# A change to a kernel

A Trainium2 kernel in raw Bass. Each change is traced through the code before it is run; then its result is given, and at the end why.

## The inputs

The reference program's inputs, by name, type and shape:

~~~text
L0_attn_x: float32 [2, 2048, 512]
L0_attn_q_w: float32 [512, 512]
L0_attn_k_w: float32 [32, 512]
L0_attn_v_w: float32 [32, 512]
L0_attn_o_w: float32 [512, 512]
L0_ffn_router_logits: float32 [512, 8]
L0_ffn_gating_einsum: float32 [8, 2, 512, 512]
L0_ffn_linear: float32 [8, 512, 512]
L0_ffn_per_expert_scale: float32 [8]
L0_ffn_router_scale: float32 [512]
L1_attn_W_in: float32 [512, 1536]
L1_attn_b_in: float32 [1536]
L1_attn_W_out: float32 [512, 512]
L1_attn_b_out: float32 [512]
L1_attn_gamma: float32 [512]
L1_attn_beta: float32 [512]
L1_ffn_gate_w: float32 [1408, 512]
L1_ffn_up_w: float32 [1408, 512]
L1_ffn_down_w: float32 [512, 1408]
L1_ffn_gate_s: float32 [1408]
L1_ffn_up_s: float32 [1408]
L1_ffn_down_s: float32 [512]
~~~

## The kernel

This version passes the check below. Parts that the changes do not touch are left out, as marked.

~~~python
from contextlib import ExitStack
import concourse.bass as bass
from concourse import mybir
F32 = mybir.dt.float32
F32R = mybir.dt.float32r
I32 = mybir.dt.int32
U32 = mybir.dt.uint32
ALU = mybir.AluOpType
ACT = mybir.ActivationFunctionType
AX = mybir.AxisListType
P = 128
B, S, D = 2, 2048, 512
T = B * S
NT = T // P
DC = D // P
E, H = 8, 512
# ... lines 17 to 20 left out
HEADS, HD = 16, 32
INTER = 1408
IC = INTER // P
# ... lines 24 to 28 left out
class Memory:
# ... lines 30 to 33 left out
    def sb(self, name, shape, dt=F32):
        return self.ctx.enter_context(self.nc.sbuf_tensor(f"{self.stage}_{name}", shape, dt))
    def ps(self, name, shape, dt=F32):
        return self.ctx.enter_context(self.nc.psum_tensor(f"{self.stage}_{name}_ps", shape, dt))
    def sem(self, name):
        handle = self.nc.alloc_semaphore(f"{self.stage}_{name}_sem")
        self.sems_held.append(handle)
# ... lines 41 to 64 left out
def setup_stage(nc, const):
    with ExitStack() as ctx:
        mem = Memory(nc, ctx, "setup")
        filled, picked = mem.sem("filled"), mem.sem("picked")
        block = ctx.enter_context(nc.Block())
        @block.gpsimd
        def _(pool):
            pool.memset(const["ident"][:], 0.0).then_inc(filled, 1)
            pool.memset(const["before"][:], 1.0).then_inc(filled, 1)
            pool.memset(const["ones"][:], 1.0).then_inc(filled, 1)
# ... lines 75 to 81 left out
def routing_stage(nc, stage, const, x, scale, logits_w, expert_scale, w_experts, box, yn, plan):
    with ExitStack() as ctx:
        mem = Memory(nc, ctx, stage)
# ... lines 85 to 132 left out
        whi_rdy, neg_rdy, wlo_in, next_in = mem.sem("whi_rdy"), mem.sem("neg_rdy"), mem.sems("wlo_in", 2), mem.sem("next_in")
# ... lines 134 to 140 left out
        block = ctx.enter_context(nc.Block())
        def piece(buf, n):
            return buf[:, n * WPIECE:(n + 1) * WPIECE]
        @block.sync
        def _(sp):
            def load(t, k):
                sp.dma_start(xb[:, k, :], x[bass.ds(t * P, P), :]).then_inc(x_in[k], 16)
            for t in range(NX):
                load(t, t)
                sp.sem_inc(y_st[t], 16)
            sp.dma_start(wl[:], logits_w).then_inc(w_in, 16)
            sp.dma_start(rs[:], scale).then_inc(w_in, 16)
# ... lines 153 to 159 left out
            for n in range(2 * WPIECES):
                arrived = raw_in[n] if n < WPIECES else next_in
                sp.dma_start(piece(box["lo"], n).bitcast(F32), w_experts[n // WPIECES, :, n % WPIECES, :]).then_inc(arrived, 16)
# ... lines 163 to 166 left out
        def _(pool):
# ... lines 168 to 193 left out
            for n in range(WPIECES):
                pool.wait_ge(neg_rdy, n + 1)
                pool.dma_start(piece(box["lo"], n).bitcast(F32), box["raw"][:, n % 2, :], accum_op=ALU.add).then_inc(wlo_in[n % 2], 16)
# ... lines 197 to 199 left out
        def _(act):
# ... lines 201 to 203 left out
            def step(t, k, i, last):
# ... lines 205 to 207 left out
                act.activation(yT[:, k % 2, :], tr[:, k % 2, :], ACT.Copy).then_inc(yT_rdy, 1)
                if not (isinstance(t, int) and t == 0):
                    keep(t - 1, (k - 1) % 2)
            def keep(t, k):
                act.wait_ge(lgT_rdy, t + 1)
                act.activation(lgT[0:E, bass.ds(t, 1), :], lgT_ps[k].unsqueeze(1), ACT.Copy).then_inc(lgT_kept, 1)
# ... lines 214 to 219 left out
            act.activation(small["egap"][:], small["gap"][:], ACT.Exp).then_inc(egap_rdy, 1)
            for n in range(WPIECES):
                act.wait_ge(raw_in[n], 16)
                act.activation(piece(box["hi"], n), piece(box["lo"], n).bitcast(F32), ACT.Copy).then_inc(whi_rdy, 1)
# ... lines 224 to 226 left out
                act.activation(box["raw"][:, n % 2, :], piece(box["hi"], n).bitcast(F32), ACT.Copy, scale=-1.0).then_inc(neg_rdy, 1)
        @block.tensor
        def _(pe):
            pe.sem_inc(yT_rdy, 4)
            pe.sem_inc(lgT_kept, 2)
            pe.wait_ge(wr_rdy, DC)
            def turn(t, k):
                pe.wait_ge(y_rdy, t + 1)
                pe.wait_ge(yT_rdy, t + 3)
                for c in range(DC):
                    ins = pe.transpose(tr[:, k % 2, c * P:(c + 1) * P], yb[:, k % NX, c * P:(c + 1) * P], const["ident"][:])
                ins.then_inc(tr_rdy, 1)
# ... lines 239 to 277 left out
        def _(dve):
# ... lines 279 to 298 left out
            def step(t, k, i, last):
# ... lines 300 to 305 left out
                dve.reciprocal(rstd[:, bass.ds(t, 1)], sd[:, bass.ds(t, 1)]).then_inc(rstd_rdy, 1)
# ... lines 307 to 355 left out
            dve.tensor_copy(plan["slot"][:].rearrange("p k t -> p (k t)"), slotf[:])
# ... lines 357 to 393 left out
def expert_stage(nc, stage, const, yn, ys, w_experts, box, plan):
    with ExitStack() as ctx:
        mem = Memory(nc, ctx, stage)
        w_hi, w_lo, raw = box["hi"], box["lo"], box["raw"]
        AHEAD = 4
# ... lines 399 to 409 left out
        at = mem.ps("at", [P, 2, H])
# ... lines 411 to 416 left out
        block = ctx.enter_context(nc.Block())
# ... lines 418 to 420 left out
        def _(pool):
# ... lines 422 to 433 left out
            def refill(j, e):
                with pool.If(e > 0):
# ... lines 436 to 439 left out
                    for n in range(WPIECES):
                        pool.wait_ge(raw_in[n % 2], read * (16 * WPIECES // 2) + 16 * (n // 2 + 1))
                        part = bass.ds(off + n * WPIECE, WPIECE)
                        pool.tensor_tensor(w_hi[:, part], raw[:, n % 2, :], const["ones"][:, 0:1].to_broadcast([P, WPIECE]), ALU.mult).then_inc(hi_w, 1)
# ... lines 444 to 450 left out
            pool.sem_inc(w_rdy, WPIECES)
# ... lines 452 to 455 left out
            for n in range(WPIECES):
                part = slice((WPIECES + n) * WPIECE, (WPIECES + n + 1) * WPIECE)
                raw_part = w_lo[:, part].bitcast(F32)
                pool.tensor_tensor(w_hi[:, part], raw_part, const["ones"][:, 0:1].to_broadcast([P, WPIECE]), ALU.mult).then_inc(hi_next, 1)
# ... lines 460 to 471 left out
        def _(sp):
            sp.sem_inc(st[0], 16)
            sp.sem_inc(st[1], 16)
# ... lines 475 to 481 left out
        def _(pe):
            warm(pe, const, tr[:, 0, 0:P], 10)
            used = pe.value_load(plan["used"][0:1, 0:1], min_val=FULL, max_val=NTL)
            def where_used(j, matmuls, done):
                if isinstance(j, int) and j >= FULL:
                    with pe.If(used > j):
                        matmuls()
                    with pe.Else():
                        pe.sem_inc(done, 1)
# ... lines 491 to 531 left out
            pe.sem_inc(xlo_rdy, 2)
            pe.sem_inc(alo_rdy, 2)
            pe.sem_inc(ac_rdy, 1)
            pe.sem_inc(dn_rdy, 2)
# ... lines 536 to 556 left out
        def _(act):
            def x_part(j, k):
                act.wait_ge(tr_rdy, j + 1)
                act.activation(x_hi[:, k, :], tr[:, k, :], ACT.Copy).then_inc(xhi_rdy, 1)
# ... lines 561 to 563 left out
            def a_part(j, k):
                act.wait_ge(at_rdy, j + 1)
                act.activation(a_hi[:, k, :], at[:, k, :], ACT.Copy).then_inc(ahi_rdy, 1)
            def out(j, k, i):
                act.wait_ge(dn_rdy, j + 3)
                act.wait_ge(st[k], 16 * (i + 1))
                act.activation(ob[:, k, :], dn[:, k, :], ACT.Copy).then_inc(ob_rdy, 1)
# ... lines 571 to 587 left out
        def _(dve):
# ... lines 589 to 594 left out
            def a_part(j, k):
                dve.wait_ge(ahi_rdy, j + 1)
                dve.tensor_tensor(a_lo[:, k, :], at[:, k, :], a_hi[:, k, :].bitcast(F32), ALU.subtract).then_inc(alo_rdy, 1)
# ... lines 598 to 610 left out
class Front:
    def __init__(self, mem, const, x, nx, ny, joined=None, x_new=None, ng=2):
        self.const, self.x, self.nx, self.ny, self.joined, self.x_to, self.ng = const, x, nx, ny, joined, x_new, ng
# ... lines 614 to 643 left out
    def gather(self, pool, begin=0, end=NT):
        ys, plan = self.joined
        for t in range(begin, end):
            if t >= self.ng:
                pool.wait_ge(self.x_rdy, t - self.ng + 1)
            for k in range(TOPK):
                pool.indirect_dma_start(
                    self.gb[:, t % self.ng, k, :], None, ys, bass.IndirectOffsetOnAxis(ap=plan["slot"][:, k, t:t + 1], axis=0),
# ... lines 652 to 670 left out
    def normalise(self, dve, t, k, i, ky, ahead):
# ... lines 672 to 678 left out
        dve.reciprocal(self.rstd[:, k % 2:k % 2 + 1], self.sd[:, k % 2:k % 2 + 1]).then_inc(self.rstd_rdy, 1)
# ... lines 680 to 687 left out
    def free(self, pe):
        pe.sem_inc(self.lo_rdy, 2)
    def turn(self, pe, t, k, ky):
        pe.wait_ge(self.y_rdy, t + 1)
        pe.wait_ge(self.lo_rdy, t + 1)
        for c in range(DC):
            ins = pe.transpose(self.tr[:, k % 2, c * P:(c + 1) * P], self.yb[:, ky, c * P:(c + 1) * P], self.const["ident"][:])
        ins.then_inc(self.tr_rdy, 1)
    def hi(self, act, t, k, to):
        act.wait_ge(self.tr_rdy, t + 1)
        act.activation(to, self.tr[:, k % 2, :].rearrange("p (c m) -> p c m", c=DC), ACT.Copy).then_inc(self.hi_rdy, 1)
# ... lines 699 to 706 left out
def projection_stage(nc, stage, const, x, x_new, joined, q_w, k_w, v_w, q_parts, kst, v, spare):
    with ExitStack() as ctx:
        mem = Memory(nc, ctx, stage)
        ys, plan = joined
        NQ = HEADS * HD
        NG, QC = NT // GA, NQ // P
        NX, NGB, NY, NQB = 8, 6, 2, 4
        AHEAD = GA
# ... lines 715 to 723 left out
        wkv_hi, wkv_lo = mem.sb("wkv_hi", [P, DC, 4 * HD], F32R), mem.sb("wkv_lo", [P, DC, 4 * HD], F32R)
        q_hi, q_lo = mem.sb("q_hi", [P, NQB, QW], F32R), mem.sb("q_lo", [P, NQB, QW], F32R)
        vT = mem.sb("vT", [HD, QW])
        tr = mem.ps("tr", [P, 2, D])
        q_ps = mem.ps("q", [P, 2, QW])
        kv_ps = mem.ps("kv", [P, QW])
        v_ps = mem.ps("v", [P, GA, HD])
# ... lines 731 to 735 left out
        block = ctx.enter_context(nc.Block())
# ... lines 737 to 739 left out
        def _(sp):
            def load(t):
                sp.dma_start(xb[:, t % NX, :], x[bass.ds(t * P, P), :]).then_inc(x_in[t % NX], 16)
            def keep(t):
                sp.wait_ge(sm["x_rdy"], t + 1)
                sp.dma_start(x_new[bass.ds(t * P, P), :], xb[:, t % NX, :]).then_inc(x_st[t % NX], 16)
# ... lines 746 to 749 left out
            def query(s):
                g, m, k = s // QC, s % QC, s % NQB
                sp.wait_ge(sm["qlo_rdy"], s + 1)
                for n, part in enumerate((q_hi, q_lo)):
# ... lines 754 to 756 left out
            for n in range(3):
                sp.dma_start(raw_kv[:, :, n * HD:(n + 1) * HD], k_w).then_inc(sm["kv_in"], 16)
            sp.dma_start(raw_kv[:, :, 3 * HD:], v_w).then_inc(sm["kv_in"], 16)
# ... lines 760 to 765 left out
            for t in range(AHEAD + 3):
                keep(t)
            for s in range(NT):
                if s + AHEAD + 3 < NT:
                    keep(s + AHEAD + 3)
# ... lines 771 to 781 left out
        def _(pool):
            def gather(t):
                if t >= NGB:
                    pool.wait_ge(sm["x_rdy"], t - NGB + 1)
                for k in range(TOPK):
                    pool.indirect_dma_start(
                        gb[:, t % NGB, k, :], None, ys, bass.IndirectOffsetOnAxis(ap=plan["slot"][:, k, t:t + 1], axis=0),
# ... lines 789 to 791 left out
            pool.memset(kst[96:98, :].bitcast(F32), 1.0).then_inc(sm["ones_rdy"], 1)
# ... lines 793 to 796 left out
        def _(pe):
            def turn(t):
                pe.wait_ge(sm["y_rdy"], t + 1)
                if t >= 2:
                    pe.wait_ge(sm["lo_rdy"], t - 1)
                for c in range(DC):
                    ins = pe.transpose(tr[:, t % 2, c * P:(c + 1) * P], yb[:, t % NY, c * P:(c + 1) * P], const["ident"][:])
                ins.then_inc(sm["tr_rdy"], 1)
            def keys_values(g):
# ... lines 806 to 812 left out
                for c in range(DC):
                    for n, (a, b) in enumerate(products((wkv_hi[:, c, :], wkv_lo[:, c, :]), (y_hi[:, g2, c, :], y_lo[:, g2, c, :]))):
                        ins = pe.matmul(kv_ps[:], a, b, start=(c == 0 and n == 0), stop=(c == DC - 1 and n == 2))
                ins.then_inc(sm["kv_rdy"], 1)
            def query(s):
# ... lines 818 to 820 left out
                for c in range(DC):
# ... lines 822 to 824 left out
                    for n, (a, b) in enumerate(products(wq, (y_hi[:, g2, c, :], y_lo[:, g2, c, :]))):
                        ins = pe.matmul(q_ps[:, s % 2, :], a, b, start=(c == 0 and n == 0), stop=(c == DC - 1 and n == 2))
                ins.then_inc(sm["q_rdy"], 1)
            def values(g):
# ... lines 829 to 831 left out
                for j in range(GA):
                    ins = pe.transpose(v_ps[:, j, :], vT[:, j * P:(j + 1) * P], const["ident"][0:HD, 0:HD])
                ins.then_inc(sm["v_rdy"], 1)
            for t in range(AHEAD):
                turn(t)
            keys_values(0)
            for s in range(NT):
                if s + AHEAD < NT:
                    turn(s + AHEAD)
# ... lines 841 to 846 left out
        def _(act):
# ... lines 848 to 852 left out
            def normalise(t):
# ... lines 854 to 856 left out
                act.activation(yb[:, t % NY, :], xb[:, t % NX, :], ACT.Identity, bias=shift[:, t % 2:t % 2 + 1], scale=rs[:, t % 2:t % 2 + 1]).then_inc(sm["y_rdy"], 1)
            def high(t):
# ... lines 859 to 861 left out
                act.activation(tile_of(y_hi, t), tr[:, t % 2, :].rearrange("p (c m) -> p c m", c=DC), ACT.Copy).then_inc(sm["hi_rdy"], 1)
            def weights_kv():
                act.wait_ge(sm["kv_in"], 64)
                act.activation(wkv_hi[:], raw_kv, ACT.Copy).then_inc(sm["kvhi_rdy"], 1)
            def weights_q(c):
                act.wait_ge(w_in[c], 16)
                act.activation(wq_hi[:, c, :], raw_q[:, c, :], ACT.Copy).then_inc(sm["qwhi_rdy"], 1)
            def keys_values(g):
                act.wait_ge(sm["kv_rdy"], g + 1)
                act.activation(kst[0:3 * HD, g * QW:(g + 1) * QW], kv_ps[0:3 * HD, :], ACT.Copy).then_inc(sm["khi_rdy"], 1)
                if g:
                    act.wait_ge(sm["v_rdy"], g)
                act.activation(vT[:], kv_ps[3 * HD:, :], ACT.Copy).then_inc(sm["vT_rdy"], 1)
            def values(g):
                act.wait_ge(sm["v_rdy"], g + 1)
                act.activation(v[:, g * GA:(g + 1) * GA, :], v_ps[:], ACT.Copy).then_inc(sm["v_kept"], 1)
            def query(s):
# ... lines 879 to 882 left out
                act.activation(q_hi[:, k, :], q_ps[:, s % 2, :], ACT.Copy).then_inc(sm["qhi_rdy"], 1)
# ... lines 884 to 919 left out
        def _(dve):
# ... lines 921 to 932 left out
            def scales(t):
# ... lines 934 to 937 left out
                dve.reciprocal(rs[:, k:k + 1], sd[:, k:k + 1]).then_inc(sm["rs_rdy"], 1)
# ... lines 939 to 949 left out
            def keys(g):
                dve.wait_ge(sm["khi_rdy"], g + 1)
                kl = kst[HD:2 * HD, g * QW:(g + 1) * QW]
                dve.tensor_tensor(kl, kv_ps[HD:2 * HD, :], kl.bitcast(F32), ALU.subtract).then_inc(sm["klo_rdy"], 1)
# ... lines 954 to 969 left out
            scales(3)
            weights_q(0)
            low(1)
            weights_q(1)
            low(2)
            weights_q(2)
            low(3)
            weights_q(3)
            front(4)
            front(5)
            scales(4)
            front(6)
            scales(5)
            for s in range(NT):
                if s + AHEAD + 3 < NT:
                    front(s + AHEAD + 3)
                if s + AHEAD + 2 < NT:
                    scales(s + AHEAD + 2)
                if s + AHEAD < NT:
                    low(s + AHEAD)
                if s % QC == 1:
                    keys(s // QC)
                if s:
                    query(s - 1)
            query(NT - 1)
QT = S // P
# ... lines 996 to 1002 stand in the diff
HPAIRS = PAIRS // 2
QUADS = (1, 3, 5)
LAG_QUAD = 3
# ... lines 1006 to 1012 stand in the diff
        mem = Memory(nc, ctx, stage)
        qst = mem.sb("qst", [P, 2, HEADS, P], F32R)
        pt = mem.sb("pt", [P, RING, HALF * P])
        pairs = mem.sb("pairs", [P, HPAIRS, HALF * P])
        mx = mem.sb("mx", [P, HEADS, KBLOCKS])
        neg = mem.sb("neg", [P, HALF])
        msplit = mem.sb("msplit", [P, 2, HALF], F32R)
# ... lines 1020 to 1035 stand in the diff
        BATCHES = N * UNITS // BATCH
        PIECES_ALL = 2 * N * UNITS
# ... lines 1038 to 1043 stand in the diff
                for lag in (LAG_QUAD, LAG_SUM):
                    half, j = divmod(p - lag, HPAIRS)
                    if 0 <= half < HALVES and (j in QUADS if lag == LAG_QUAD else j > QUADS[-1]):
                        due.append((half, j))
            return due
        def sums_until(half, j):
            return half * SUMS + (QUADS.index(j | 1) + 1 if j <= QUADS[-1] else len(QUADS) + j - QUADS[-1])
        @block.sync
        def _(sp):
            def load(x):
                n, h = divmod(x, 2)
                k = n % 2
                for r, part in enumerate((0, 0, 1)):
                    src = q_parts[part, h * HALF * HD:(h + 1) * HALF * HD, n * P:(n + 1) * P].rearrange("(h d) q -> d h q", d=HD)
                    sp.dma_start(qst[r * HD:(r + 1) * HD, k, h * HALF:(h + 1) * HALF, :].bitcast(F32), src).then_inc(q_in[k][h], 16)
            def maxima(x):
                n, h = divmod(x, 2)
                sp.wait_ge(mT_kept, x + 1)
                for part in range(2):
                    row = KROWS + part
                    sp.dma_start(qst[row:row + 1, n % 2, h * HALF:(h + 1) * HALF, :].bitcast(F32),
                                 mT[part * HALF:(part + 1) * HALF, :]).then_inc(m_in[h], 16)
            for x in range(4):
                load(x)
            for c in range(DC):
                sp.dma_start(raw[:, c, :], o_w[:, c, :]).then_inc(w_in, 16)
            maxima(0)
            for x in range(HALVES):
                if x + 1 < HALVES:
                    maxima(x + 1)
                if x + 4 < HALVES:
                    sp.wait_ge(s_rdy, HPIECES * (x + 1))
# ... lines 1076 to 1084 stand in the diff
                kt, g = divmod(r, 2)
                if r == 0:
                    pe.wait_ge(m_in[h], n * 32 + 32)
# ... lines 1088 to 1094 stand in the diff
                n, h = divmod(half, 2)
# ... lines 1096 to 1124 stand in the diff
                else:
# ... lines 1126 to 1157 stand in the diff
            act.sem_inc(pair_rdy, RING // 2)
# ... lines 1159 to 1164 stand in the diff
                if g == 0:
# ... lines 1166 to 1172 stand in the diff
                pool.wait_ge(whi_rdy, c + 1)
                pool.tensor_tensor(w_lo[:, c, :], raw[:, c, :], w_hi[:, c, :].bitcast(F32), ALU.subtract)
            for p in range(N * PAIRS):
# ... lines 1176 to 1182 stand in the diff
                    pool.dma_start(pairs[:, j - 1, :], pairs[:, j, :], accum_op=ALU.add).then_inc(quad_in[QUADS.index(j)], 16)
        @block.vector
        def _(dve):
            dve.sem_inc(mT_rdy, 1)
            def maxi(a):
                half, r = divmod(a, HPIECES)
# ... lines 1189 to 1198 stand in the diff
                dve.wait_ge(neg_rdy, 2 * half + 2)
                dve.tensor_tensor(msplit[:, 1, :], neg[:], msplit[:, 0, :].bitcast(F32), ALU.subtract).then_inc(ms_rdy, 1)
            def keep(half):
                n, h = divmod(half, 2)
# ... lines 1203 to 1249 stand in the diff
        NX = 4
        a_hi = mem.sb("a_hi", [P, 2, D], F32R)
        a_lo = mem.sb("a_lo", [P, 2, D], F32R)
        xb = mem.sb("xb", [P, NX, D])
        ob = mem.sb("ob", [P, 2, D])
        pr = mem.ps("pr", [P, 2, D])
        x_in, st = mem.sems("x_in", NX), mem.sems("st", 2)
        hi_rdy, lo_rdy, pr_rdy, ob_rdy = (mem.sem(n) for n in ("hi_rdy", "lo_rdy", "pr_rdy", "ob_rdy"))
        block = ctx.enter_context(nc.Block())
        def rows(t):
            return attn[:, bass.ds(t, 1)].rearrange("p a h m -> p a (h m)")
        @block.sync
        def _(sp):
            def load(t, k):
                sp.dma_start(xb[:, k, :], x[bass.ds(t * P, P), :]).then_inc(x_in[k], 16)
            for k in range(2):
                sp.sem_inc(st[k], 16)
            for t in range(NX):
                load(t, t)
            def step(t, k, i, last):
                sp.wait_ge(ob_rdy, t + 3)
                sp.dma_start(x_new[bass.ds(t * P, P), :], ob[:, k % 2, :]).then_inc(st[k % 2], 16)
                if not last:
                    load(t + NX, k)
            looped(sp, NT, NX, step)
            for k in range(2):
                sp.wait_ge(st[k], 16 * (NT // 2 + 1))
        @block.scalar
        def _(act):
            act.sem_inc(pr_rdy, 2)
            def step(t, k, i, last):
                act.wait_ge(pr_rdy, t + 1)
                act.activation(a_hi[:, k % 2, :].unsqueeze(1), rows(t), ACT.Copy).then_inc(hi_rdy, 1)
# ... lines 1283 to 1298 left out
        def _(pe):
            pe.sem_inc(ob_rdy, 2)
            def step(t, k, i, last):
                pe.wait_ge(lo_rdy, t + 1)
                pe.wait_ge(ob_rdy, t + 1)
                for c in range(DC):
                    cut = slice(c * P, (c + 1) * P)
                    for n, (a, b) in enumerate(products((a_hi[:, k % 2, cut], a_lo[:, k % 2, cut]), (w_hi[:, c, :], w_lo[:, c, :]))):
# ... lines 1307 to 1311 left out
def ffn_stage(nc, stage, const, x, x_new, joined, w_gate, w_up, w_down, gate_s, up_s, down_s, x_out):
    with ExitStack() as ctx:
        mem = Memory(nc, ctx, stage)
# ... lines 1315 to 1322 left out
        HALVES = -(-IC // 2)
        rb, ob = mem.sb("rb", [P, GF, D]), mem.sb("ob", [P, GF, D])
        gs, us, ds_ = mem.sb("gs", [P, IC]), mem.sb("us", [P, IC]), mem.sb("ds", [P, D])
        diff, total, flag = mem.sb("diff", [P, 3 * HALVES]), mem.sb("total", [P, 1]), mem.sb("flag", [1, 1], I32)
        gu = mem.ps("gu", [P, 2, 2, FW])
        dn = mem.ps("dn", [P, GF, D])
# ... lines 1329 to 1333 left out
        gu_rdy, sg_rdy, h_rdy, hhi_rdy, hlo_rdy, dn_rdy, o_half, o_rdy = (
            mem.sem(n) for n in ("gu_rdy", "sg_rdy", "h_rdy", "hhi_rdy", "hlo_rdy", "dn_rdy", "o_half", "o_rdy"))
        block = ctx.enter_context(nc.Block())
        NG = NT // GF
        res = x_new if joined else x
        AHEAD = 3
# ... lines 1340 to 1354 left out
        def _(sp):
# ... lines 1356 to 1376 left out
            for g in range(NG):
                for j in range(GF):
                    sp.wait_ge(o_rdy, g * GF + (j + 1))
# ... lines 1380 to 1384 left out
                for j in range(GF):
                    sp.wait_ge(o_rdy, g * GF + (j + 3))
# ... lines 1387 to 1409 left out
        def _(pe):
            f.free(pe)
            pe.sem_inc(h_rdy, 2)
            pe.sem_inc(o_rdy, 2)
            pe.sem_inc(hlo_rdy, 2)
            def turn(g):
                for j in range(GF):
                    f.turn(pe, g * GF + j, j, j)
            def passes(a, b, low):
                return [(x, y) for x, y, is_low in zip(*zip(*products(a, b)), (False, True, False)) if low or not is_low]
            def up(g, g2, m, low):
                k = (g2 * IC + m) % 2
                pe.wait_ge(h_rdy, g * IC + (m + 1))
                for q, (hi, lo) in enumerate(((wg_hi, wg_lo), (wu_hi, wu_lo))):
                    for c in range(DC):
                        ab = passes((y_hi[:, g2, c, :], y_lo[:, g2, c, :]), (hi[:, m, c * P:(c + 1) * P], lo[:, m, c * P:(c + 1) * P]), low)
                        for n, (y, w) in enumerate(ab):
                            ins = pe.matmul(gu[:, k, q, :], w, y, start=(c == 0 and n == 0), stop=(c == DC - 1 and n == len(ab) - 1))
                ins.then_inc(gu_rdy, 1)
            def compare():
                pe.wait_ge(diff_rdy, 2)
                pe.wait_ge(h_rdy, IC + 1)
                pe.matmul(gu[0:1, 1, 0, 0:1], const["ones"][:, 0:1], total[:], start=True, stop=True).then_inc(diff_rdy, 1)
            def down(g, j, low, first=False):
                pe.wait_ge(o_rdy, g * GF + (j + 1))
                for m in range(IC):
# ... lines 1436 to 1443 left out
                    for n, (a, b) in enumerate(ab):
                        ins = pe.matmul(dn[:, j, :], a, b, start=(m == 0 and n == 0), stop=(m == IC - 1 and n == len(ab) - 1))
                ins.then_inc(dn_rdy, 1)
            def step(g, g2, low):
# ... lines 1448 to 1450 left out
                if exists(g + 1):
                    turn(g + 1)
# ... lines 1453 to 1455 left out
            turn(0)
# ... lines 1457 to 1461 left out
            turn(1)
# ... lines 1463 to 1474 left out
        def _(act):
# ... lines 1476 to 1478 left out
            def high(m):
                act.wait_ge(gu_in[m], 32)
                act.activation(wu_hi[:, m, :], raw_u[:, m, :], ACT.Copy).then_inc(whi_u, 1)
# ... lines 1482 to 1491 left out
            def gate(g, m):
                k = (g * IC + m) % 2
                act.wait_ge(gu_rdy, g * IC + (m + 1))
                act.activation(sg[:, k, :], gu[:, k, 0, :], ACT.Silu, scale=gs[:, m:m + 1]).then_inc(sg_rdy, 1)
            def part(g, m):
                act.wait_ge(h_rdy, g * IC + (m + 3))
                act.activation(h_hi[:, m, :], hf[:, (g * IC + m) % 2, :], ACT.Copy).then_inc(hhi_rdy, 1)
# ... lines 1499 to 1525 left out
            for q in range(HALVES):
                if q == HALVES - 2:
# ... lines 1528 to 1545 left out
        def _(dve):
# ... lines 1547 to 1567 left out
            def output(g, j):
                dve.wait_ge(dn_rdy, g * GF + (j + 1))
                if g:
                    dve.wait_ge(st[j], 16 * g)
                dve.tensor_tensor(ob[:, j, :], dn[:, j, :], ds_[:], ALU.mult).then_inc(o_half, 1)
                dve.wait_ge(o_half, g * GF + (j + 1))
                dve.wait_ge(r_in[j], 16 * (g + 1))
                dve.tensor_tensor(ob[:, j, :], ob[:, j, :], rb[:, j, :], ALU.add).then_inc(o_rdy, 1)
# ... lines 1576 to 1618 left out
            dve.wait_ge(cmp_rdy, 3 * HALVES)
            dve.tensor_reduce(total[:], diff[:], AX.X, ALU.add).then_inc(diff_rdy, 1)
# ... lines 1621 to 1641 left out
def keyvalue_stage(nc, stage, const, x, w_kv, w_qT, w_out, b_kv, b_q, b_out, gamma, beta, beta_row, angles, x_out):
    with ExitStack() as ctx:
        mem = Memory(nc, ctx, stage)
# ... lines 1645 to 1672 left out
        asum, half, afac = mem.sb("asum", [P, DC]), mem.sb("half", [P, 1]), mem.sb("afac", [P, DC])
# ... lines 1674 to 1684 left out
        block = ctx.enter_context(nc.Block())
        SUMS_AT, PARTS_AT = NB, NB + 2
        LATE_PARTS = 2
        LEAD = 3
        @block.sync
        def _(sp):
# ... lines 1691 to 1704 left out
            for t in range(NT):
                if t + LEAD + 2 < NT:
                    sp.wait_ge(sm["y2_rdy"], t + LEAD + 1)
# ... lines 1708 to 1735 left out
        def _(pe):
            def turn(t):
                k = t % 2
                pe.wait_ge(sm["y2_rdy"], t + 1)
                if t >= 2:
                    pe.wait_ge(sm["yT_rdy"], t - 1)
                    pe.wait_ge(sm["tlo_rdy"], t - 1)
                for c in range(DC):
                    ins = pe.transpose(tr[:, k, c * P:(c + 1) * P], y2[:, k, c * P:(c + 1) * P], const["ident"][:])
                ins.then_inc(sm["tr_rdy"], 1)
# ... lines 1746 to 1770 left out
            def sums(b):
                pe.wait_ge(sm["acc_rdy"], (b + 1) * NB)
                if b:
                    pe.wait_ge(sm["a_kept"], b)
                for c in range(DC):
                    ins = pe.matmul(a_ps[:, c:c + 1], acc[:, b, c * P:(c + 1) * P], const["ones"][:, 0:1], start=True, stop=True)
                ins.then_inc(sm["a_rdy"], 1)
# ... lines 1778 to 1793 left out
            def out(t):
# ... lines 1795 to 1807 left out
                ins.then_inc(sm["o_rdy"], 1)
# ... lines 1809 to 1856 left out
        def _(act):
            def roots(t):
# ... lines 1859 to 1863 left out
                act.activation(sd[:, k, 1:2], mv[:, k, 1:2], ACT.Sqrt, bias=eps2[:], scale=1.0 + LN_EPS).then_inc(sm["sd_rdy"], 1)
            def normalise(t):
# ... lines 1866 to 1869 left out
                act.activation(y2[:, k, :], xb[:, k, :], ACT.Identity, bias=shift_x[:, t, 1:2], scale=rs[:, k, 1:2]).then_inc(sm["y2_rdy"], 1)
            def high(t):
# ... lines 1872 to 1875 left out
                act.activation(t_hi[:, k, :], tr[:, k, :], ACT.Copy).then_inc(sm["thi_rdy"], 1)
            def keep(t):
                act.activation(yT[:, t, :], tr[:, t % 2, :], ACT.Copy).then_inc(sm["yT_rdy"], 1)
            def weight(c):
                act.wait_ge(w_in[c], 16)
                act.activation(wk_hi[:, c, :], raw[:, 2 * c:2 * c + 2, :].rearrange("p h d -> p (h d)"), ACT.Copy, scale=gam[:, c:c + 1]).then_inc(sm["whi_rdy"], 1)
# ... lines 1882 to 1890 left out
            def mixed(b, m):
                act.wait_ge(sm["m_rdy"], b * DC + m + 1)
                act.activation(m_hi[b][:, m, :], m_ps[:], ACT.Copy, scale=gam[:, m:m + 1]).then_inc(sm["mhi_rdy"], 1)
            def high_again(t):
                if t < 2:
                    act.wait_ge(sm["kv_rdy"], NT - 1 + t)
                else:
                    act.wait_ge(sm["o_rdy"], t - 1)
                act.activation(t_hi[:, t % 2, :], yT[:, t, :], ACT.Copy).then_inc(sm["ohi_rdy"], 1)
# ... lines 1900 to 1929 left out
            def whole(t):
                act.wait_ge(xs_in[t % NX], 16 * (t // NX + 1))
                act.wait_ge(sm["scale_rdy"], t + 1)
                act.activation(xb[:, t % NX, :], xb[:, t % NX, :], ACT.Identity, bias=shift_x[:, t, 0:1], scale=scale_x[:, t:t + 1]).then_inc(sm["xy_rdy"], 1)
# ... lines 1934 to 1942 left out
        def _(dve):
# ... lines 1944 to 1952 left out
            def scales(t):
# ... lines 1954 to 1957 left out
                dve.reciprocal(rs[:, k, :], sd[:, k, :]).then_inc(sm["rs_rdy"], 1)
# ... lines 1959 to 1984 left out
            def gather(t):
                k, b = t % 2, t // NB
                dve.wait_ge(sm["nrm_rdy"], t + 1)
                dve.reciprocal(rn[:], nrm[:, k, :]).then_inc(sm["rn_rdy"], 1)
# ... lines 1989 to 1997 left out
            def shares(b):
                dve.wait_ge(sm["a_rdy"], b + 1)
                dve.tensor_copy(asum[:], a_ps[:]).then_inc(sm["a_kept"], 1)
                dve.wait_ge(sm["a_kept"], b + 1)
                dve.tensor_scalar(half[:], asum[:, 0:1], 0.25, 0.5, ALU.mult, ALU.add).then_inc(sm["half_rdy"], 1)
                dve.tensor_scalar(afac[:, 2:DC], asum[:, 2:DC], 0.5, 0.5, ALU.mult, ALU.add).then_inc(sm["af_rdy"], 1)
                dve.wait_ge(sm["half_rdy"], b + 1)
                dve.scalar_tensor_tensor(afac[:, 0:1], asum[:, 1:2], 0.25, half[:], ALU.mult, ALU.add).then_inc(sm["af_rdy"], 1)
                dve.scalar_tensor_tensor(afac[:, 1:2], asum[:, 1:2], -0.25, half[:], ALU.mult, ALU.add).then_inc(sm["af_rdy"], 1)
                dve.wait_ge(sm["af_rdy"], 3 * (b + 1))
                dve.wait_ge(sm["wo_in"], 48)
                if b:
                    dve.wait_ge(sm["b_rdy"], b)
                for c in range(DC):
                    dve.tensor_scalar(aw[:, c, :], wo[:, c, :], afac[:, c:c + 1], None, ALU.mult).then_inc(sm["aw_rdy"], 1)
            def query_bias(t):
# ... lines 2014 to 2019 left out
                elif 4 + DC <= t < 4 + 2 * DC:
                    c = t - 4 - DC
                    dve.wait_ge(sm["weighed_rdy"], DC)
                    dve.tensor_reduce(qb[:, c:c + 1], weighed[:, c, :], AX.X, ALU.add).then_inc(sm["qsum_rdy"], 1)
                elif t == 4 + 2 * DC:
# ... lines 2025 to 2027 left out
                    for c in range(DC):
                        dve.tensor_scalar(qb_w[:, c, :], const["ones"][:], qb[:, c:c + 1], None, ALU.mult).then_inc(sm["qbw_rdy"], 1)
# ... lines 2030 to 2042 left out
            for c in range(DC):
                dve.tensor_scalar(bet_w[:, c, :], const["ones"][:], bet[:, c:c + 1], None, ALU.mult).then_inc(sm["bet_rdy"], 1)
# ... lines 2045 to 2081 left out
            for t in range(NT):
                b, k, o = t // NB, t % 2, t % 4
                dve.wait_ge(sm["o_rdy"], t + 1)
# ... lines 2085 to 2101 left out
def build(nc, a, out):
    def scratch(name, shape):
        return nc.dram_tensor(name, shape, F32, kind="Internal").ap()
# ... lines 2105 to 2107 left out
    with ExitStack() as ctx:
        mem = Memory(nc, ctx, "all")
        const = {"ident": mem.sb("ident", [P, P]), "before": mem.sb("before", [P, P]), "ones": mem.sb("ones", [P, P]), "eps": mem.sb("eps", [P, 1])}
        plan = {"slot": mem.sb("slot", [P, TOPK, NT], U32), "weight": mem.sb("weight", [P, TOPK, NT])}
# ... lines 2112 to 2124 left out
        with ExitStack() as attended:
            outputs = Memory(nc, attended, "attended")
            attn = outputs.sb("attn", [P, NT, 2, 2 * P])
            ow_hi, ow_lo = outputs.sb("ow_hi", [P, DC, D], F32R), outputs.sb("ow_lo", [P, DC, D], F32R)
            with ExitStack() as attention:
                held = Memory(nc, attention, "attention")
                kst, v = held.sb("kst", [P, T], F32R), held.sb("v", [P, NT, HD])
# ... lines 2132 to 2176 left out
~~~

## The check

Each version is built for the chip and then run in the instruction-level simulator with its race detector on. The run must end, and the outputs must be finite and agree with the reference within bounds. A version can fail by a data race, a semaphore race, a deadlock, NaN or inf, wrong values, a read of memory that it has not written, or a refusal by the build. The simulator fills memory that was never written with NaN and refuses most reads of bytes that still belong to an earlier tile.

## Change 1, to the kernel above

~~~diff
--- before.py
+++ after.py
@@ -996,7 +996,7 @@
 HALF = HEADS // 2
 UNITS = 2 * QT
 BATCH = 4
-BANKS = 3
+SBANKS, MBANKS = 3, 4
 LEAD = 24
 RING = 8
 PAIRS = UNITS // 2
@@ -1006,7 +1006,6 @@
 LAG_SUM = 2
 KBLOCKS = S // (4 * P)
 PIECES = 4
-TURN_AT = 4
 KROWS = 3 * HD
 def attention_stage(nc, stage, const, q_parts, kst, v, attn, o_w, w_hi, w_lo):
     with ExitStack() as ctx:
@@ -1020,16 +1019,18 @@
         mT = mem.sb("mT", [2 * HALF, P])
         inv = mem.sb("inv", [P, 2 * P])
         raw = mem.sb("raw", [P, DC, D])
-        sc = mem.ps("sc", [P, BANKS, 4 * P])
-        am = mem.ps("am", [P, BANKS, 4 * P])
-        pv = mem.ps("pv", [P, 2, 2, 2 * P])
+        kept = mem.sb("kept", [P, 2, 2, 2 * P])
+        sc = mem.ps("sc", [P, SBANKS, 4 * P])
+        am = mem.ps("am", [P, MBANKS, 4 * P])
+        pv = mem.ps("pv", [P, 2, 2 * P])
         q_in = [mem.sems(f"q_in{k}_", 2) for k in range(2)]
         m_in = mem.sems("m_in", 2)
         quad_in = mem.sems("quad_in", len(QUADS))
         w_in, whi_rdy = mem.sem("w_in"), mem.sem("whi_rdy")
-        am_rdy, mx_rdy, neg_rdy, ms_rdy, mT_rdy, mT_kept, s_rdy, p_rdy, pv_rdy, pair_rdy, sum_rdy, inv_rdy, o_rdy = (
+        am_rdy, mx_rdy, neg_rdy, ms_rdy, mT_rdy, mT_kept, s_rdy, p_rdy, pv_rdy, pair_rdy, sum_rdy, inv_rdy, o_rdy, vals_kept, sums_kept = (
             mem.sem(n) for n in ("am_rdy", "mx_rdy", "neg_rdy", "ms_rdy", "mT_rdy", "mT_kept", "s_rdy",
-                                 "p_rdy", "pv_rdy", "pair_rdy", "sum_rdy", "inv_rdy", "o_rdy"))
+                                 "p_rdy", "pv_rdy", "pair_rdy", "sum_rdy", "inv_rdy", "o_rdy",
+                                 "vals_kept", "sums_kept"))
         block = ctx.enter_context(nc.Block())
         N = B * QT
         HALVES = 2 * N
@@ -1038,6 +1039,18 @@
         HPIECES = 2 * QT
         PER_HALF = QT // BATCH
         SUMS = len(QUADS) + HPAIRS - 1 - QUADS[-1]
+        AHEAD = 2 * BATCH + SBANKS
+        def turn_due(c, i):
+            half, at = divmod(c + 2, PER_HALF)
+            return half if at == 0 and i == 3 and 0 <= half < HALVES else None
+        am_use = []
+        for c in range(-LEAD // BATCH, BATCHES):
+            for i in range(2 * BATCH):
+                if 2 * (c * BATCH + LEAD) + i < PIECES_ALL:
+                    am_use.append(("max", 2 * (c * BATCH + LEAD) + i))
+                if turn_due(c, i) is not None:
+                    am_use.append(("turn", turn_due(c, i)))
+        am_slot = {use: k for k, use in enumerate(am_use)}
         def batch_sums(c):
             due = []
             for p in range(c * BATCH // 2, (c + 1) * BATCH // 2):
@@ -1076,9 +1089,13 @@
                     load(x + 4)
         @block.tensor
         def _(pe):
-            pe.sem_inc(mx_rdy, BANKS)
-            pe.sem_inc(p_rdy, BANKS)
-            pe.sem_inc(o_rdy, 2)
+            pe.sem_inc(p_rdy, SBANKS)
+            def am_bank(use):
+                k = am_slot[use]
+                if k >= MBANKS:
+                    kind, which = am_use[k - MBANKS]
+                    pe.wait_ge(mx_rdy if kind == "max" else mT_kept, which + 1)
+                return k % MBANKS
             def score(s):
                 half, r = divmod(s, HPIECES)
                 n, h = divmod(half, 2)
@@ -1088,7 +1105,7 @@
                 pe.wait_ge(p_rdy, s + 1)
                 hh = h * HALF + g * 4
                 o = (n // QT) * S + kt * P
-                pe.matmul(sc[:, s % BANKS, :], kst[0:KROWS + 2, o:o + P], qst[0:KROWS + 2, n % 2, hh:hh + 4, :],
+                pe.matmul(sc[:, s % SBANKS, :], kst[0:KROWS + 2, o:o + P], qst[0:KROWS + 2, n % 2, hh:hh + 4, :],
                           start=True, stop=True).then_inc(s_rdy, 1)
             def maxi(a):
                 half, r = divmod(a, HPIECES)
@@ -1096,29 +1113,24 @@
                 hd, block = divmod(r, KBLOCKS)
                 if r == 0:
                     pe.wait_ge(q_in[n % 2][h], (n // 2) * 48 + 48)
-                pe.wait_ge(mx_rdy, a + 1)
+                bank = am_bank(("max", a))
                 o = (n // QT) * S + block * 4 * P
-                pe.matmul(am[:, a % BANKS, :], qst[0:KROWS, n % 2, h * HALF + hd, :], kst[0:KROWS, o:o + 4 * P],
+                pe.matmul(am[:, bank, :], qst[0:KROWS, n % 2, h * HALF + hd, :], kst[0:KROWS, o:o + 4 * P],
                           start=True, stop=True).then_inc(am_rdy, 1)
             def turn(half):
-                h = half % 2
                 pe.wait_ge(ms_rdy, half + 1)
-                pe.wait_ge(o_rdy, half + 1)
-                pe.transpose(pv[0:2 * HALF, h, 0, 0:P], msplit[:].rearrange("p s h -> p (s h)").bitcast(F32),
+                bank = am_bank(("turn", half))
+                pe.transpose(am[0:2 * HALF, bank, 0:P], msplit[:].rearrange("p s h -> p (s h)").bitcast(F32),
                              const["ident"][:]).then_inc(mT_rdy, 1)
             def values(u):
                 half, kt = divmod(u, QT)
-                n, h = divmod(half, 2)
-                if kt == 0:
-                    pe.wait_ge(o_rdy, half + 1)
-                    pe.wait_ge(mT_kept, half + 1)
-                pe.wait_ge(p_rdy, BANKS + 2 * u + 2)
+                n = half // 2
+                pe.wait_ge(p_rdy, SBANKS + 2 * u + 2)
                 for j in range(4):
-                    ins = pe.matmul(pv[HD * j:HD * (j + 1), h, 0, :], v[:, (n // QT) * QT + kt, :], pt[:, u % RING, 2 * P * j:2 * P * (j + 1)],
+                    ins = pe.matmul(pv[HD * j:HD * (j + 1), 0, :], v[:, (n // QT) * QT + kt, :], pt[:, u % RING, 2 * P * j:2 * P * (j + 1)],
                                     start=(kt == 0), stop=(kt == QT - 1), skip_group_check=True)
                 ins.then_inc(pv_rdy, 1)
             def sums(half, j):
-                h = half % 2
                 if j in QUADS:
                     pe.wait_ge(quad_in[QUADS.index(j)], 16 * (half + 1))
                     slot = j - 1
@@ -1126,32 +1138,35 @@
                     pe.wait_ge(pair_rdy, RING // 2 + half * HPAIRS + j + 1)
                     slot = j
                 for i in range(4):
-                    ins = pe.matmul(pv[HD * i:HD * (i + 1), h, 1, :], const["ones"][:, 0:HD], pairs[:, slot, 2 * P * i:2 * P * (i + 1)],
+                    ins = pe.matmul(pv[HD * i:HD * (i + 1), 1, :], const["ones"][:, 0:HD], pairs[:, slot, 2 * P * i:2 * P * (i + 1)],
                                     start=False, stop=(j == HPAIRS - 1), skip_group_check=True)
                 ins.then_inc(sum_rdy, 1)
-            for a in range(2 * LEAD):
-                maxi(a)
-                if a == HPIECES + 2 * TURN_AT:
-                    turn(0)
-            for s in range(BANKS):
-                score(s)
-            for c in range(BATCHES):
+            for c in range(-LEAD // BATCH, BATCHES):
+                if c == 0:
+                    for s in range(SBANKS):
+                        score(s)
                 for i in range(2 * BATCH):
-                    a, s = 2 * (c * BATCH + LEAD) + i, 2 * c * BATCH + BANKS + i
+                    a, s = 2 * (c * BATCH + LEAD) + i, 2 * c * BATCH + SBANKS + i
                     if a < PIECES_ALL:
                         maxi(a)
-                    if s < PIECES_ALL:
+                    if turn_due(c, i) is not None:
+                        turn(turn_due(c, i))
+                    if c >= 0 and s < PIECES_ALL:
                         score(s)
-                    half, at = divmod(c + 2, PER_HALF)
-                    if at == 0 and i == 1 and half < HALVES:
-                        turn(half)
-                for half, j in batch_sums(c):
-                    sums(half, j)
+                if c < 0:
+                    continue
+                half, at = divmod(c, PER_HALF)
+                if at == 0 and half:
+                    pe.wait_ge(vals_kept, half)
+                if at == 1 and half:
+                    pe.wait_ge(sums_kept, half)
+                for done, j in batch_sums(c):
+                    sums(done, j)
                 for u in range(c * BATCH, (c + 1) * BATCH):
                     values(u)
-            for c in range(BATCHES, BATCHES + max(LAG_QUAD, LAG_SUM)):
-                for half, j in batch_sums(c):
-                    sums(half, j)
+            pe.wait_ge(vals_kept, HALVES)
+            for done, j in batch_sums(BATCHES):
+                sums(done, j)
         @block.scalar
         def _(act):
             act.sem_inc(pv_rdy, RING)
@@ -1159,6 +1174,17 @@
             act.wait_ge(w_in, 16 * DC)
             for c in range(DC):
                 act.activation(w_hi[:, c, :], raw[:, c, :], ACT.Copy).then_inc(whi_rdy, 1)
+            def keep_values(half):
+                if half >= 2:
+                    act.wait_ge(o_rdy, half - 1)
+                act.wait_ge(pv_rdy, RING + QT * (half + 1))
+                act.activation(kept[:, half % 2, 0, :], pv[:, 0, :], ACT.Copy).then_inc(vals_kept, 1)
+            def keep_sums(half):
+                if half >= 2:
+                    act.wait_ge(inv_rdy, PIECES * (half - 1))
+                act.wait_ge(sum_rdy, SUMS * (half + 1))
+                act.wait_ge(pv_rdy, RING + min(QT * (half + 1) + BATCH, N * UNITS))
+                act.activation(kept[:, half % 2, 1, :], pv[:, 1, :], ACT.Copy).then_inc(sums_kept, 1)
             for s in range(PIECES_ALL):
                 u, g = divmod(s, 2)
                 act.wait_ge(s_rdy, s + 1)
@@ -1166,7 +1192,15 @@
                     act.wait_ge(pv_rdy, u + 1)
                     if u % 2 == 0:
                         act.wait_ge(pair_rdy, u // 2 + 1)
-                act.activation(pt[:, u % RING, g * 4 * P:(g + 1) * 4 * P], sc[:, s % BANKS, :], ACT.Exp, scale=HD ** -0.5).then_inc(p_rdy, 1)
+                act.activation(pt[:, u % RING, g * 4 * P:(g + 1) * 4 * P], sc[:, s % SBANKS, :], ACT.Exp, scale=HD ** -0.5).then_inc(p_rdy, 1)
+                c, i = divmod(s + 1 - AHEAD, 2 * BATCH)
+                half, at = divmod(c, PER_HALF)
+                if i == 0 and at == PER_HALF - 1 and half >= 0:
+                    keep_values(half)
+                if i == 0 and at == 0 and half > 0:
+                    keep_sums(half - 1)
+            keep_values(HALVES - 1)
+            keep_sums(HALVES - 1)
         @block.gpsimd
         def _(pool):
             for c in range(DC):
@@ -1176,7 +1210,7 @@
                 half, j = divmod(p, HPAIRS)
                 if half:
                     pool.wait_ge(sum_rdy, sums_until(half - 1, j))
-                pool.wait_ge(p_rdy, BANKS + 4 * p + 4)
+                pool.wait_ge(p_rdy, SBANKS + 4 * p + 4)
                 pool.tensor_tensor(pairs[:, j, :], pt[:, 2 * p % RING, :], pt[:, (2 * p + 1) % RING, :], ALU.add).then_inc(pair_rdy, 1)
                 if j in QUADS:
                     pool.wait_ge(pair_rdy, RING // 2 + p + 1)
@@ -1189,10 +1223,10 @@
                 hd, block = divmod(r, KBLOCKS)
                 hh = (half % 2) * HALF + hd
                 dve.wait_ge(am_rdy, a + 1)
-                dve.tensor_reduce(mx[:, hh, block:block + 1], am[:, a % BANKS, :], AX.X, ALU.max).then_inc(mx_rdy, 1)
+                dve.tensor_reduce(mx[:, hh, block:block + 1], am[:, am_slot["max", a] % MBANKS, :], AX.X, ALU.max).then_inc(mx_rdy, 1)
             def split(half):
                 h = half % 2
-                dve.wait_ge(mx_rdy, BANKS + HPIECES * (half + 1))
+                dve.wait_ge(mx_rdy, HPIECES * (half + 1))
                 dve.tensor_reduce(neg[:], mx[:, h * HALF:(h + 1) * HALF, :], AX.X, ALU.max, negate=True).then_inc(neg_rdy, 1)
                 dve.wait_ge(mT_rdy, half + 1)
                 dve.tensor_reduce(msplit[:, 0, :], mx[:, h * HALF:(h + 1) * HALF, :], AX.X, ALU.max, negate=True).then_inc(neg_rdy, 1)
@@ -1203,47 +1237,38 @@
                 dve.wait_ge(mT_rdy, half + 2)
                 if half:
                     dve.wait_ge(m_in[1 - h], n * 32 + (32 if h else 0))
-                dve.tensor_copy(mT[:], pv[0:2 * HALF, h, 0, 0:P]).then_inc(mT_kept, 1)
+                dve.tensor_copy(mT[:], am[0:2 * HALF, am_slot["turn", half] % MBANKS, 0:P]).then_inc(mT_kept, 1)
             def shares(half, piece):
                 if piece == 0:
-                    dve.wait_ge(sum_rdy, SUMS * (half + 1))
-                    dve.wait_ge(o_rdy, half + 2)
+                    dve.wait_ge(sums_kept, half + 1)
+                    if half:
+                        dve.wait_ge(o_rdy, half)
                 cut = slice(2 * P // PIECES * piece, 2 * P // PIECES * (piece + 1))
-                dve.reciprocal(inv[:, cut], pv[:, half % 2, 1, cut]).then_inc(inv_rdy, 1)
+                dve.reciprocal(inv[:, cut], kept[:, half % 2, 1, cut]).then_inc(inv_rdy, 1)
             def output(half):
                 n, h = divmod(half, 2)
                 dve.wait_ge(inv_rdy, PIECES * (half + 1))
-                dve.tensor_tensor(attn[:, n, h, :], pv[:, h, 0, :], inv[:], ALU.mult).then_inc(o_rdy, 1)
-            for a in range(2 * LEAD):
-                maxi(a)
-                if a == HPIECES - 1:
-                    split(0)
-                if a == HPIECES + 2 * TURN_AT:
-                    keep(0)
-            for c in range(BATCHES):
+                dve.wait_ge(vals_kept, half + 1)
+                dve.tensor_tensor(attn[:, n, h, :], kept[:, h, 0, :], inv[:], ALU.mult).then_inc(o_rdy, 1)
+            for c in range(-LEAD // BATCH, BATCHES):
                 for i in range(2 * BATCH):
                     a = 2 * (c * BATCH + LEAD) + i
                     if a < PIECES_ALL:
                         maxi(a)
-                    half, at = divmod(c + 2, PER_HALF)
-                    if at == 0 and i == 3 and half < HALVES:
-                        keep(half)
-                    half, at = divmod(c - PER_HALF, PER_HALF)
-                    if half < 0:
-                        continue
-                    if at == 0 and i == 2 * BATCH - 1:
-                        for piece in range(PIECES - 1):
-                            shares(half, piece)
-                    if at == 1 and i == 5:
-                        shares(half, PIECES - 1)
-                    if at == 1 and i == 2 * BATCH - 1:
+                    if turn_due(c, i) is not None:
+                        keep(turn_due(c, i))
+                half, at = divmod(c + 3, PER_HALF)
+                if at == 0 and 0 <= half < HALVES:
+                    split(half)
+                half, at = divmod(c - PER_HALF - 1, PER_HALF)
+                if half >= 0:
+                    shares(half, at)
+                    if at == PIECES - 1:
                         output(half)
-                half, at = divmod(c + 3, PER_HALF)
-                if at == 0 and half < HALVES:
-                    split(half)
-            for piece in range(PIECES):
-                shares(HALVES - 1, piece)
-            output(HALVES - 1)
+            for half in range((BATCHES - PER_HALF - 1) // PER_HALF, HALVES):
+                for piece in range(max(0, BATCHES - PER_HALF * (half + 1) - 1), PIECES):
+                    shares(half, piece)
+                output(half)
 def output_stage(nc, stage, const, attn, w_hi, w_lo, x, x_new):
     with ExitStack() as ctx:
         mem = Memory(nc, ctx, stage)
~~~

### Trace

1. Hunks in order.
- `BANKS` becomes `SBANKS, MBANKS = 3, 4`; `TURN_AT` goes.
- New SBUF `kept`; `am` has 4 banks; `pv` becomes `[P, 2, 2 * P]`; new semaphores `vals_kept`, `sums_kept`.
- `turn_due`, `am_use`, `am_slot` give the order of `am` uses; `AHEAD` is new too.
- PE: presets of `mx_rdy`, `o_rdy` go; `am_bank`; `turn` writes `am`; `values` and `sums` lose `h`; new loop.
- ACT: `keep_values`, `keep_sums` copy `pv` to `kept`.
- Pool: rename.
- DVE: `am_slot` banks, `split` count, reads of `kept`, new schedule.

2. Numbers. QT=16, HALF=8, UNITS=32, PAIRS=16, HPAIRS=8, N=32, HALVES=64, BATCHES=256, PIECES_ALL=2048, HPIECES=32, PER_HALF=4, SUMS=3+8-1-5=5, AHEAD=11.

3. PSUM space. `sc` is 3 banks, `am` 4, `pv` 2×256 fp32 = 2 KiB = 1 bank: 8 of 8. `pv[:, 0, :]` and `pv[:, 1, :]` share that bank, as each old `pv[:, h]` did. `kept` adds 4 KiB per partition; the SBUF total cannot be formed from the printed lines.

4. When sums run. Pair p of lag L lands in batch c where p+L is 2c or 2c+1, one batch covering 2 pairs. For half H (base batch 4H): quad j=1 at p=8H+4, batch 4H+2; j=3 at 8H+6, batch 4H+3; j=5 at 8H+8, batch 4H+4; j=6 at 8H+8 and j=7 at 8H+9, batch 4H+4. For H=63 the last three fall in batch 256, which `batch_sums(BATCHES)` covers. All 5 sums per half are issued.

5. Written-bits of the single bank. `values` carries `start=(kt == 0)`; `sums` always `start=False`. The Trainium skill, PSUM — Partial Sum Buffer, states that a first matmul clears the bits, not the data, of the whole bank on its quadrants, and that a later matmul overwrites where the bit is clear. Does the start of half H+1 cut the sums of half H? In batch 4H+4, `sums(done, j)` is issued before `values(u)`, and matmuls run in program order, so H's sums finish first. The start then clears bits over columns 256..511, the data stays for `keep_sums`, and the first sum of H+1 (batch 4H+6) overwrites. For H=0, `values(0)` in batch 0 clears bits before batch 2. Each j group owns its quadrant (`HD * j`). The old `turn` into `pv` never supplied the clearing needed.

6. ACT placement. `c, i = divmod(s + 1 - AHEAD, 8)`: i==0 at s=8c+10. PE batch c issues scores 8c+3..8c+10. So ACT acts just after the exp of the last score of batch c.
`keep_values(H)` at c=4H+3 waits `pv_rdy >= 8 + 16(H+1)`, i.e. values up to u=16H+15, in batch 4H+3. Those need `p_rdy >= 3+2u+2`, exps through s=32H+31; ACT has issued through 32H+34. Met.
PE meanwhile enters batch 4H+4: `score(s)` waits `p_rdy >= s+1`, exps through s-3. Scores 32H+35..37 need exps through 32H+34, done; 32H+38 blocks until ACT leaves `keep_values`, which depends on earlier PE work and, from H=2 on, on DVE's `output(H-2)` (step 10). No cycle.

7. Bank conflict on `pv`. During `keep_values(H)`, earlier PE writes to the bank are the batch 4H+3 sums and values, issued before the `values` whose increment ACT waits on. Later writes are batch 4H+4 sums and values, behind `pe.wait_ge(vals_kept, half)` with half=H+1, met by the (H+1)-th copy. Both sides are ordered.
`keep_sums(H)` at c=4H+4, s=32H+42: waits `sum_rdy >= 5(H+1)` and `pv_rdy >= 8+16(H+1)+4`, values through 16H+19, the last of batch 4H+4. Those need exps through 32H+39: done. The next `pv` write is batch 4H+5, at==1, behind `pe.wait_ge(sums_kept, half)`. Batch 4H+5 has no sums, and its values follow the wait.

8. Do the sums of batch 4H+4 depend on ACT work stuck behind a keep? Pair j=7, p=8H+7, needs `p_rdy >= 3+4p+4`, exps through 32H+31, issued before `keep_values`. Pool's `sum_rdy` wait names half H-1 only. Free.

9. Tail. `keep_values(63)` in loop would need s=8·255+10=2050 > 2047, so only the trailing call runs; `keep_values(62)` at s=2018 and `keep_sums(62)` at c=252, s=2026 run in loop. `keep_values(63)` waits 8+1024 = all values. PE waits `vals_kept >= 64`, then sums; `keep_sums(63)` waits `sum_rdy >= 320` and `pv_rdy >= 8+min(1028, 1024)`. Each half is kept exactly once.

10. `kept` reuse. `keep_values(H)` waits `o_rdy >= H-1`; with no preset that means `output(H-2)`, the last reader of slot `H % 2`. `keep_sums(H)` waits `inv_rdy >= 4(H-1)`, the shares of H-2. DVE runs `shares(H, at)` at c=4H+5+at and `output(H)` at c=4H+8. `output(H-2)` is at c=4H, after DVE maxis of batch 4H, which PE issues in batch 4H, before ACT's c=4H+3. `shares(H,0)` at the end of DVE batch 4H+5 waits `sums_kept >= H+1`, needing PE batch 4H+4 only. `inv` reuse: `o_rdy >= half` is `output(H-1)`, at c=4H+4. First reads of `kept` follow `sums_kept`/`vals_kept`.

11. DVE tail. Start (256-5)//4=62. Half 62 ran pieces 0..2 at c=253..255; tail range starts at 256-252-1=3, then output. Half 63 starts at max(0,-1)=0. `output(61)` ran at c=252. Complete.

12. `am` rotation. `-LEAD // BATCH` = -6; a runs from 0. `am_use` matches the PE and DVE orders (max, then turn). `am_bank` waits for the reader of use k-4: `mx_rdy >= a+1` (no preset, counts reduces) or `mT_kept >= half+1`. DVE reads in the same order, so bank reuse is ordered. The transpose writes partitions 0..15 of a bank nobody else holds; every `am` matmul has `start=True`. `am_rdy` counts maxis only, so `a+1` still matches.

13. `split` and `turn`. `split(H)` at the end of c=4H-3; last a there is 2(4c+24)+7 = 32H+31, and it waits `mx_rdy >= 32(H+1)`. For H=0, c=-3, a=31. `turn(H)` at c=4H-2, i=3 waits `ms_rdy >= H+1`. `keep(H)` waits `mT_rdy >= H+2` (preset 1) and `m_in[1-h]` for `maxima(H-1)`. SP issues that after `s_rdy >= 32(H-2)`, scores through 32H-65, long issued by batch 4H-2. `load(x+4)` feeds maxi of half x+4, a=32x+128 at c=4x+10; it waits scores through 32x+31 (batch 4x+3). `score` of half H, s=32H, sits in batch 4H-1 at i=5 and needs `maxima(H)`, after `keep(H)` in batch 4H-2 and SP's `s_rdy >= 32(H-1)`. For H=0, scores at c=0 follow `turn(0)` at c=-2.
`mx` slot reuse: maxi of half H+2 writes it on DVE 4 batches after `split(H)`, whose reads `neg_rdy` confirmed.

14. Removed waits. `o_rdy` and `mT_kept` in `values` and `o_rdy` in `turn` guarded DVE reads of `pv`; DVE no longer touches `pv`. ACT Copy from PSUM to SBUF fp32 is legal. New semaphores have one incrementing engine each.

15. Weighing. No deadlock, bit fault or unordered access was found. The riskiest new access is ACT reading the one `pv` bank between PE writes; `pe.wait_ge(vals_kept, half)`, `pe.wait_ge(sums_kept, half)` and the `pv_rdy` wait in `keep_sums` close it. Remaining risk is SBUF space for `kept` and the exact 8-bank fit. The version should pass.

Verdict before the run: it passes the check (chance of passing: 82 in 100).

### Result

The version passed the check. It also gave the right result on a Trainium2 chip.

## Why change 1 passed

A near version read memory that it had not written, or went out of bounds:

~~~text
RuntimeError: Attempt to read data for psum tensor attend_pv_ps (id: 17) accessed memory that's potentially conflicting with
  - expert0_dn_ps (line 37, 
~~~

From that version to this one:

~~~diff
--- before.py
+++ after.py
@@ -1196,5 +1196,5 @@
                 c, i = divmod(s + 1 - AHEAD, 2 * BATCH)
                 half, at = divmod(c, PER_HALF)
-                if i == 0 and at == PER_HALF - 1:
+                if i == 0 and at == PER_HALF - 1 and half >= 0:
                     keep_values(half)
                 if i == 0 and at == 0 and half > 0:
~~~

The weakest place is ACT's schedule of `keep_values`, which runs into negative numbers on the first trips. At s=2, `divmod(s + 1 - AHEAD, 2 * BATCH)` is divmod(-8, 8) = (-1, 0), and `divmod(c, PER_HALF)` is (-1, 3). So `i == 0 and at == PER_HALF - 1` holds with half = -1, and only `half >= 0` stops the call.

Without it, `keep_values(-1)` waits for `pv_rdy >= RING + QT * (half + 1)`, which is 8 and is already met by `act.sem_inc(pv_rdy, RING)`. PE issues `values(0)` only after `score(10)`, which needs the exps through s=7, and those of s=3 to s=7 are queued on ACT behind the copy. The copy of `pv[:, 0, :]` therefore reads bytes that this stage has not written. The message names `attend_pv_ps` against `expert0_dn_ps`, likely the earlier holder of those bytes. The rule is the simulator's refusal of such a read; the trigger comes from the code.

The extra call would also leave `vals_kept` one ahead, so `pe.wait_ge(vals_kept, half)` would pass one copy early (not run).

With the guard, that wait and `pe.wait_ge(sums_kept, half)` keep PE writes apart from ACT's reads of the single `pv` bank. The Trainium skill, "PSUM — Partial Sum Buffer", requires such guarding by bank and quadrant.

The trace in hindsight. Steps 5 and 7 decided it: the sums of a half precede the next `start=(kt == 0)`, and both copies are fenced by `vals_kept`, `sums_kept` and `pv_rdy`.

Step 6 has a gap: "i==0 at s=8c+10" was never run for c=-1 (s=2), so the guard `half >= 0` went untested. Step 9's "Each half is kept exactly once" leaves out the call for half = -1, which that guard stops.

The result settles the two open doubts: `kept` fits in SBUF, and 3+4+1 = 8 banks build. Step 3 left the SBUF total open because lines were left out.

To carry over. When a change schedules a call through `divmod` of an index minus an offset, run the first trips by hand, where the quotient is negative. Check that a guard blocks the call there, because a semaphore preset can meet the wait at once.
